# A change to a kernel

A Trainium2 kernel in Tile for eight cores. Each change is traced through the code before it is run; then its result is given, and at the end why.

## The kernel

This version passes the check below. Parts that the changes do not touch are left out, as marked.

~~~python
from contextlib import ExitStack
import concourse.bass as bass
import concourse.tile as tile
from concourse import mybir
BF = mybir.dt.bfloat16
F16 = mybir.dt.float16
F32 = mybir.dt.float32
U8 = mybir.dt.uint8
ALU = mybir.AluOpType
ACT = mybir.ActivationFunctionType
AX = mybir.AxisListType
ALL = [list(range(8))]
MAGIC = 1536.0
def input_shard_spec():
    q4 = ("core_b", "hbm")
    all8 = ("core_a", "core_b", "hbm")
    return {
        "x": ("core_a", None, None),
        "ctx_4096": ("core_a", None, None),
        "L0_attn_conv_w": (q4, None),
        "L0_attn_conv_b": (q4,),
        "L0_attn_Wx": (None, q4),
# ... lines 23 to 31 left out
def kernel(tc: tile.TileContext, ins: dict, outs: list) -> None:
    nc = tc.nc
    V, S, G, T = nc.vector, nc.scalar, nc.gpsimd, nc.tensor
# ... lines 35 to 39 left out
    P = es.enter_context(tc.sbuf_pool(name="P", bufs=1))
    X_es, O_es, SC_es, PRE_es = ExitStack(), ExitStack(), ExitStack(), ExitStack()
    XP = X_es.enter_context(tc.sbuf_pool(name="XP", bufs=1, side="right"))
    DR = es.enter_context(tc.tile_pool(name="DR", bufs=1, space=bass.MemoryType.DRAM))
# ... lines 44 to 46 left out
    def bank():
        return psA.tile([128, 512], F32, name="bank")
    def ybank():
        return psY.tile([128, 512], F32, name="ybank")
    def tbank(dt=BF):
        return psT.tile([128, 1024], dt, name="tbank")
    def bcast(stream, dst, src, pattern="R p f -> S p R f", kind="repeat"):
        with tc.collective(replica_groups=ALL, shared_outs=[dst], sems=1, stream=stream) as cc:
            inc = cc.remote_dma_broadcast_einops(dst, src, remote_sem=cc.sems[0], **{kind: pattern})
            cc.wait_inc(cc.sems[0], inc, acquire=[dst])
    ident = P.tile([128, 128], BF, name="ident")
    ident16 = P.tile([128, 128], F16, name="ident16")
    ones = P.tile([128, 128], BF, name="ones")
    mhalf = P.tile([128, 8], F32, name="mhalf")
    nmagic = P.tile([128, 1], F32, name="nmagic")
    qs_b = P.tile([128, 4], BF, name="qs_b")
    qs = P.tile([128, 4], F32, name="qs")
    qinv = P.tile([128, 4], F32, name="qinv")
    nzp = P.tile([128, 2], F32, name="nzp")
    s12 = P.tile([128, 1], F32, name="s12")
    s11 = P.tile([128, 1], F32, name="s11")
    A_sb = P.tile([128, 4, 16], F32, name="A_sb")
    vecs = P.tile([128, 12], F32, name="vecs")
    diagD = P.tile([128, 4, 128], BF, name="diagD")
    wdtT = P.tile([64, 4, 128], BF, name="wdtT")
    dtT = P.tile([64, 512], BF, name="dtT")
    bcn = P.tile([128, 4, 32], BF, name="bcn")
    CT = P.tile([16, 512], BF, name="CT")
    u = P.tile([128, 4, 512], BF, name="u")
    gate = P.tile([128, 4, 512], BF, name="gate")
    xo = P.tile([128, 1024], BF, name="xo")
    yrecv = [P.tile([128, 8, 128], BF, name=f"yrecv{c}") for c in range(4)]
    ys = [P.tile([128, 2, 512], BF, name=f"ys{i}") for i in range(2)]
    snds = {}
    def new_snd(tag):
        snds[tag] = P.tile([128, 2816], BF, name="snd_" + tag, tag="snd", bufs=2)
    ctxq = XP.tile([128, 8, 1024], BF, name="ctxq")
# ... lines 84 to 88 left out
    G.affine_select(out=ident[:], in_=ones[:], compare_op=ALU.is_equal, fill=0.0, base=0,
                    pattern=[[-1, 128]], channel_multiplier=1)
    S.preload_act_table_set("silu_and_others")
    PE_E, ACT_E, DVE_E, POOL_E, SP_E = (mybir.EngineType.PE, mybir.EngineType.Activation, mybir.EngineType.DVE,
                                        mybir.EngineType.Pool, mybir.EngineType.SP)
    def keep_warm(n):
        ps = bank()
        for _ in range(n):
            m = T.matmul(ps[:].rearrange("p (a t) -> p a t", a=4), ones[:], ones[:].unsqueeze(1).to_broadcast([128, 4, 128]), start=True, stop=True)
        return m
    RW_es, P2_es = ExitStack(), ExitStack()
    RW = RW_es.enter_context(tc.sbuf_pool(name="RW", bufs=1, side="right"))
    raw_g = RW.tile([128, 3, 1024], BF, name="raw_g", tag="gd", bufs=1)
    raw_u = RW.tile([128, 3, 1024], BF, name="raw_u")
    R2 = P2_es.enter_context(tc.sbuf_pool(name="PRE2", bufs=1, side="right"))
    xT = R2.tile([128, 8, 512], BF, name="xT")
    wTg = R2.tile([128, 4, 8, 128], BF, name="wTg")
    raw_o = R2.tile([128, 2048], BF, name="raw_o")
    craw67 = [R2.tile([128, 1024], BF, name=f"craw{k}") for k in (6, 7)]
    R = PRE_es.enter_context(tc.sbuf_pool(name="PRE", bufs=1))
    x_sb = R.tile([128, 4, 1024], BF, name="x_sb")
    xns = [R.tile([128, 1024], BF, name=f"xn{i}") for i in range(4)]
    dconv = R.tile([128, 2, 4, 128], BF, name="dconv")
    up = [R.tile([128, 516], BF, name=f"up{c}") for c in range(4)]
    wi = [R.tile([128, 1024], BF, name=f"wi{c}") for c in range(8)]
    wT = [R.tile([128, 8, 128], BF, name=f"wT{c}") for c in range(4)]
    craw = [R.tile([128, 1024], BF, name=f"craw{k}") for k in range(6)] + craw67
    acc = [R.tile([128, 512], F32, name=f"acc{c}") for c in range(2)]
# ... lines 117 to 119 left out
    def load_x(j):
        nc.sync.dma_start(out=x_sb[:, j, :], in_=x[0, j * 128:(j + 1) * 128, :])
    def load_wi(c):
        row = (c // 4) * 2048 + (c % 4) * 128
        nc.sync.dma_start(out=wi[c][:], in_=W_in[bass.ds(q * 512 + row, 128), :])
    def load_ctx(k):
        nc.sync.dma_start(out=craw[k][:], in_=ctx[0, k * 128:(k + 1) * 128, :])
    def load_gu(raw, nm):
        nc.sync.dma_start(out=raw[:, 0:2, :], in_=ins[nm][0:256, :].rearrange("(i p) k -> p i k", p=128))
        nc.sync.dma_start(out=raw[0:88, 2, :], in_=ins[nm][256:344, :])
    cw_b = R.tile([128, 4, 4], BF, name="cw_b")
    vec_b = R.tile([12, 128], BF, name="vec_b")
    wx_b = R.tile([96, 512], BF, name="wx_b")
    wdt_b = R.tile([128, 4, 64], BF, name="wdt_b")
    A_b = R.tile([128, 4, 16], BF, name="A_b")
    bcw_b = R.tile([128, 32], BF, name="bcw_b")
    dtw_b = R.tile([64, 1], BF, name="dtw_b")
# ... lines 137 to 164 left out
    def pow_rs(mv, pool, tag, s2=None):
        ve = pool.tile([128, 1], F32, name="ve" + tag)
        if s2 is None:
            V.tensor_scalar(ve[:], mv[:, 1:2], 1e-5, None, op0=ALU.add)
        else:
            V.tensor_scalar(ve[:], mv[:, 1:2], 1e-5, s2, op0=ALU.add, op1=ALU.mult)
        rs = pool.tile([128, 1], F32, name="rs" + tag)
        G.tensor_tensor(rs[:], ve[:], mhalf[:, 0:1], op=ALU.pow)
        return rs
    lst = [R.tile([128, 2, 6], F32, name=f"stx{j}") for j in range(4)]
    lmv = [R.tile([128, 2], F32, name=f"mvx{j}") for j in range(4)]
    lrs = [None] * 4
    a1 = R.tile([128, 4], F32, name="a1")
    def bn(j, i):
        V.bn_stats(lst[j][:, i, :], x_sb[:, j, i * 512:(i + 1) * 512])
    def fin(j):
        V.bn_aggr(lmv[j][:], lst[j][:])
        lrs[j] = pow_rs(lmv[j], R, f"x{j}")
    def norm_x(j):
        if j == 1:
            V.tensor_scalar(xns[j][:], x_sb[:, j, :], a1[:, 1:2], lrs[j][:], op0=ALU.add, op1=ALU.mult)
        else:
            V.tensor_scalar(xns[j][:], x_sb[:, j, :], lmv[j][:, 0:1], lrs[j][:], op0=ALU.subtract, op1=ALU.mult)
    def t_x(j, eng):
        pt = psY.tile([128, 1024], BF, name="ybank")
        for k in range(8):
            T.transpose(pt[:, k * 128:(k + 1) * 128], xns[j][:, k * 128:(k + 1) * 128], ident[:])
        return lambda: eng(xT[:, :, j * 128:(j + 1) * 128], pt[:].rearrange("p (k t) -> p k t", k=8))
    def t_wi(c, eng):
        pt = tbank()
        for k in range(8):
            T.transpose(pt[:, k * 128:(k + 1) * 128], wi[c][:, k * 128:(k + 1) * 128], ident[:])
        dst = wT[c][:] if c < 4 else wTg[:, c - 4, :, :]
        return lambda: eng(dst.rearrange("p k t -> p (k t)"), pt[:])
    pin = {}
    def inproj(c, hf):
        if hf == 0:
            pin[c] = bank()
        for k in range(8):
            T.matmul(pin[c][:, hf * 256:(hf + 1) * 256], wT[c][:, k, :], xT[:, k, hf * 256:(hf + 1) * 256],
                     start=(k == 0), stop=(k == 7))
    def evac_up(c, a=0, b=512):
        S.copy(up[c][:, 4 + a:4 + b], pin[c][:, a:b])
    for c in range(4):
# ... lines 209 to 220 left out
    lrs[1] = R.tile([128, 1], F32, name="rsx1")
# ... lines 222 to 237 left out
    ex2 = t_x(2, V.tensor_copy)
    G.affine_select(out=dconv[:], in_=cw_b[:, 2:4, :].unsqueeze(3).to_broadcast([128, 2, 4, 128]),
                    compare_op=ALU.is_equal, fill=0.0, base=0, pattern=[[0, 2], [0, 4], [-1, 128]], channel_multiplier=1)
    ex2()
    norm_x(3)
    V.tensor_copy(qs[:], qs_b[:])
    V.reciprocal(qinv[:], qs[:])
    V.tensor_scalar(nzp[:, 0:1], qs[:, 1:2], -1.0, None, op0=ALU.mult)
    V.tensor_scalar(nzp[:, 1:2], qs[:, 3:4], -1.0, None, op0=ALU.mult)
    inproj(0, 0)
    ew3 = t_wi(3, V.tensor_copy)
    ex3 = t_x(3, V.tensor_copy)
    ew3()
    ex3()
    inproj(1, 0)
    wxT = R.tile([128, 4, 96], BF, name="wxT")
    pt = tbank()
    T.transpose(pt[:, 0:12], vec_b[:], ident[0:12, 0:12])
    for c in range(4):
        T.transpose(pt[:, 128 + c * 96:128 + (c + 1) * 96], wx_b[:, c * 128:(c + 1) * 128], ident[0:96, 0:96])
    V.tensor_copy(vecs[:], pt[:, 0:12])
    S.copy(wxT[:].rearrange("p c t -> p (c t)"), pt[:, 128:512])
    evac_up(0, 0, 256)
    inproj(2, 0)
    evac_up(1, 0, 256)
    inproj(3, 0)
    cw = R.tile([128, 2, 4], F32, name="cw")
    V.tensor_copy(cw[:], cw_b[:, 0:2, :])
    def conv_v(c, a):
        o = acc[c][:, a:a + 256]
        V.tensor_scalar(o, up[c][:, 1 + a:257 + a], cw[:, c, 0:1], None, op0=ALU.mult)
        for k in range(1, 4):
            V.scalar_tensor_tensor(o, up[c][:, 1 + k + a:257 + k + a], cw[:, c, k:k + 1], o, op0=ALU.mult, op1=ALU.add)
    conv_v(0, 0)
    conv_v(1, 0)
    inproj(0, 1)
    evac_up(0, 256, 512)
    conv_v(0, 256)
    inproj(1, 1)
    evac_up(1, 256, 512)
    conv_v(1, 256)
    V.tensor_mul(s12[:], qs[:, 0:1], qs[:, 2:3])
    V.tensor_mul(s11[:], qs[:, 0:1], qs[:, 0:1])
    def ctx_quant(k):
        q8 = R.tile([128, 1024], U8, name="q8c", bufs=2)
        G.tensor_scalar(q8[:], craw[k][:], qinv[:, 2:3], qs[:, 3:4], op0=ALU.mult, op1=ALU.add)
        G.tensor_scalar(ctxq[:, k, :], q8[:], 1.0, nzp[:, 1:2], op0=ALU.mult, op1=ALU.add)
    def silu_u(c, src):
        S.activation(u[:, c, :], src, ACT.Silu, bias=vecs[:, c:c + 1])
    def conv_pe(c):
        pc = ybank()
        for k in range(4):
            T.matmul(pc[:], dconv[:, c - 2, k, :], up[c][:, 1 + k:513 + k], start=(k == 0), stop=(k == 3))
        return pc
    def absmax(am, i, p, w):
        V.tensor_reduce(am[0:w, i:i + 1], p, axis=AX.X, op=ALU.max, apply_absolute_value=True)
    def scale_fin(am, n, w, tag):
        if n > 1:
            V.tensor_reduce(am[0:w, n:n + 1], am[0:w, 0:n], axis=AX.X, op=ALU.max)
        a = am[0:w, n:n + 1] if n > 1 else am[0:w, 0:1]
        sw = RW.tile([128, 1], F32, name="sw" + tag)
        V.tensor_scalar(sw[0:w, :], a, 1.0 / 127.0, 1e-8, op0=ALU.mult, op1=ALU.max)
        iw = RW.tile([128, 1], F32, name="iw" + tag)
        V.reciprocal(iw[0:w, :], sw[0:w, :])
        return sw, iw
    GU = ((0, 128), (128, 128), (256, 88))
    DCH = ((0, 1024), (1024, 2048), (2048, 2752))
    am_g = [RW.tile([128, 1], F32, name=f"amg{i}") for i in range(3)]
    am_u = [RW.tile([128, 1], F32, name=f"amu{i}") for i in range(3)]
    am_d = RW.tile([128, 8], F32, name="amd")
    scales = {}
    def absmax_gu(raw, am, i):
        absmax(am[i], 0, raw[0:GU[i][1], i, :], GU[i][1])
    def quant_g(i):
        r0, w = GU[i]
        sw, iw = scale_fin(am_g[i], 1, w, f"g{i}")
        t16 = R.tile([128, 1024], F16, name="t16", bufs=2)
        V.tensor_scalar(t16[0:w, :], raw_g[0:w, i, :], iw[0:w, :], MAGIC, op0=ALU.mult, op1=ALU.add)
        V.tensor_scalar(raw_g[0:w, i, :], t16[0:w, :], MAGIC, sw[0:w, :], op0=ALU.subtract, op1=ALU.mult)
    ctx_quant(0)
    G.affine_select(out=diagD[:], in_=vecs[:, 8:12].unsqueeze(2).to_broadcast([128, 4, 128]),
                    compare_op=ALU.is_equal, fill=0.0, base=0, pattern=[[0, 4], [-1, 128]], channel_multiplier=1)
    for k in range(1, 4):
        ctx_quant(k)
    inproj(2, 1)
    evac_up(2)
    inproj(3, 1)
    evac_up(3)
    pc2 = conv_pe(2)
    pc3 = conv_pe(3)
    silu_u(0, acc[0][:])
    silu_u(2, pc2[:])
    silu_u(1, acc[1][:])
    silu_u(3, pc3[:])
    absmax_gu(raw_g, am_g, 0)
    absmax_gu(raw_g, am_g, 1)
    pw = bank()
    def pw_mm(i, c):
        for j in range(4):
            T.matmul(pw[:, j * 96:(j + 1) * 96], u[:, c, j * 128:(j + 1) * 128], wxT[:, c, :],
                     start=(i == 0 and j == 0), stop=(i == 3 and j == 3))
    pw_mm(0, 0)
    eg = t_wi(4, S.copy)
# ... lines 341 to 344 left out
    part = R.tile([128, 384], BF, name="part")
    V.tensor_copy(part[:], pw[:, 0:384])
    recv = R.tile([128, 8, 384], BF, name="recv")
# ... lines 348 to 350 left out
    for c in range(5, 8):
        t_wi(c, S.copy)()
    def gate_mm(c, ps, k0=0, k1=8):
        for k in range(k0, k1):
            T.matmul(ps[:], wTg[:, c, k, :], xT[:, k, :], start=(k == 0), stop=(k == 7))
    def gate_silu(c, ps):
        return S.activation(gate[:, c, :], ps[:], ACT.Silu)
    pg0, pg1 = bank(), bank()
# ... lines 359 to 363 left out
    pt = tbank()
    for c in range(4):
        T.transpose(pt[0:64, c * 128:(c + 1) * 128], wdt_b[:, c, :], ident[:])
    bcw = R2.tile([128, 32], F32, name="bcw")
    V.tensor_copy(bcw[:], bcw_b[:])
    dtw = R.tile([64, 1], F32, name="dtw")
    V.tensor_copy(dtw[:], dtw_b[:])
    V.tensor_scalar(wdtT[:].rearrange("p c t -> p (c t)"), pt[0:64, 0:512], dtw[:], None, op0=ALU.mult)
    V.tensor_copy(A_sb[:], A_b[:])
    V.tensor_copy(ident16[:], ident[:])
    pss = bank()
    for r in range(4):
        T.matmul(pss[:, 0:384], ident[:], recv[:, bass.ds(b4 + r, 1), :].rearrange("p a t -> p (a t)"),
                 start=(r == 0), stop=(r == 3))
    gate_mm(1, pg1)
    pss3 = pss[:, 0:384].rearrange("p (j f) -> p j f", j=4)
    sq = R2.tile([128, 4, 96], F32, name="sq")
    S.activation(sq[:].rearrange("p j f -> p (j f)"), pss[:, 0:384], ACT.Square)
    gate_silu(1, pg1)
    ms = R2.tile([128, 12], F32, name="ms")
    V.tensor_reduce(ms[:, 0:4], sq[:, :, 0:64], axis=AX.X, op=ALU.add)
    V.tensor_scalar(ms[:, 0:4], ms[:, 0:4], 1.0 / 64, 1e-6, op0=ALU.mult, op1=ALU.add)
    rss = R2.tile([128, 12], F32, name="rss")
    G.tensor_tensor(rss[:, 0:4], ms[:, 0:4], mhalf[:, 0:4], op=ALU.pow)
    V.tensor_reduce(ms[:, 4:12].rearrange("p (j h) -> p j h", j=4),
                    sq[:, :, 64:96].rearrange("p j (h n) -> p j h n", h=2), axis=AX.X, op=ALU.add)
    V.tensor_scalar(ms[:, 4:12], ms[:, 4:12], 1.0 / 16, 1e-6, op0=ALU.mult, op1=ALU.add)
    G.tensor_tensor(rss[:, 4:12], ms[:, 4:12], mhalf[:], op=ALU.pow)
    absmax_gu(raw_u, am_u, 0)
    dtn = R2.tile([128, 4, 64], BF, name="dtn")
    V.tensor_tensor(dtn[:], pss3[:, :, 0:64], rss[:, 0:4].unsqueeze(2).to_broadcast([128, 4, 64]), op=ALU.mult)
    ptd = tbank()
    for j in range(4):
        T.transpose(ptd[0:64, j * 128:(j + 1) * 128], dtn[:, j, :], ident[:])
    V.tensor_copy(dtT[:], ptd[0:64, 0:512])
    PRE_es.close()
    WG = es.enter_context(tc.sbuf_pool(name="WG", bufs=1, reuse_waits="tile"))
    SC = SC_es.enter_context(tc.sbuf_pool(name="SC", bufs=1, reuse_waits="tile"))
    dB = SC.tile([128, 4, 16, 128], BF, name="dB")
    dl = [SC.tile([128, 512], F32, name=f"dl{c}") for c in range(4)]
    duT = [SC.tile([128, 4, 128], BF, name=f"duT{c}") for c in range(4)]
    Cb = SC.tile([128, 16, 512], BF, name="Cb")
    wg = WG.tile([128, 8, 8 * 344], BF, name="wg")
    def delta_mm(c, ps):
        T.matmul(ps[:], wdtT[:, c, :], dtT[:], start=True, stop=True)
        return ps
    def softplus(c, ps):
        S.activation(dl[c][:], ps[:], ACT.Softplus, bias=vecs[:, 4 + c:5 + c])
    def make_du(c, eng):
        du = SC.tile([128, 512], BF, name=f"du{c}", tag="du", bufs=1)
        eng.tensor_tensor(du[:], dl[c][:], u[:, c, :], op=ALU.mult)
        return du
    def trans_du(c, du):
        pt = tbank()
        for j in range(4):
            T.transpose(pt[:, j * 128:(j + 1) * 128], du[:, j * 128:(j + 1) * 128], ident[:])
        return duT[c][:].rearrange("p j d -> p (j d)"), pt[:, 0:512]
    S.preload_act_table_set("softplus")
    softplus(0, delta_mm(0, psT.tile([128, 512], F32, name="tbank")))
    S.preload_act_table_set("exp_and_others")
    sc = R2.tile([128, 4, 2, 16], F32, name="sc")
# ... lines 425 to 428 left out
    for j in range(4):
        T.transpose(ptc[0:16, j * 128:(j + 1) * 128], bcn[:, j, 16:32], ident[:])
    for n0, n1 in ((1, 2), (2, 4), (4, 8), (8, 12), (12, 16)):
        for j in range(4):
            G.affine_select(out=dB[:, j, n0:n1, :],
                            in_=bcn[:, j, n0:n1].unsqueeze(2).to_broadcast([128, n1 - n0, 128]),
                            compare_op=ALU.is_equal, fill=0.0, base=0,
                            pattern=[[0, n1 - n0], [-1, 128]], channel_multiplier=1)
    for j in range(4):
        V.tensor_scalar(dB[:, j, 0, :], ident[:], bcn[:, j, 0:1], None, op0=ALU.mult)
    V.tensor_copy(CT[:], ptc[0:16, 0:512])
    du = make_du(0, V)
    V.tensor_copy(*trans_du(0, du))
    cdram = DR.tile([16, 512], BF, name="cdram")
    nc.sync.dma_start(out=cdram[:], in_=CT[:])
    for n0 in range(0, 16, 4):
        nc.sync.dma_start(out=Cb[:, n0:n0 + 4, :], in_=cdram[n0:n0 + 4, :].partition_broadcast(128))
    nc.sync.dma_start(out=raw_o[:], in_=ins["L0_attn_W_out"][:, :])
    load_ctx(6)
    load_ctx(7)
    nc.sync.dma_start(out=xo[:], in_=x[0, bass.ds(q * 128, 128), :])
    ms_all.__exit__(None, None, None)
    py = [None] * 4
    hs, hcs, exps, pool_mult = {}, {}, {}, {}
    def step(c, n):
        if n == 0:
            py[c] = ybank()
            T.matmul(py[c][:], diagD[:, c, :], u[:, c, :], start=True, stop=False)
        pb = bank()
        if c < 3:
            T.matmul(pb[:, 0:256].rearrange("p (a t) -> p a t", a=2), ident[:], ones[:].unsqueeze(1).to_broadcast([128, 2, 128]), start=True, stop=True)
        for j in range(4):
            T.matmul(pb[:, j * 128:(j + 1) * 128], duT[c][:, j, :], dB[:, j, n, :], start=True, stop=True)
        dA = SC.tile([128, 512], F32, name=f"dA{c}_{n}", tag="dA", bufs=5)
        exps[c, n] = S.activation(dA[:], dl[c][:], ACT.Exp, scale=A_sb[:, c, n:n + 1])
        h = SC.tile([128, 512], BF, name=f"h{c}_{n}", tag="h", bufs=6)
        V.tensor_tensor_scan(h[:], dA[:], pb[:], 0.0, op0=ALU.mult, op1=ALU.add)
        hs[c, n] = h
    def times_c(c, n, eng):
        hC = SC.tile([128, 512], BF, name=f"hC{c}_{n}", tag="hC", bufs=3)
        pool_mult[c, n] = eng.tensor_tensor(hC[:], hs[c, n][:], Cb[:, n, :], op=ALU.mult)
        hcs[c, n] = hC
    def add_y(c, n):
        T.matmul(py[c][:], ident[:], hcs[c, n][:], start=False, stop=(n == 15))
    def finish_c(c):
        y = ys[c % 2]
        yv = y[:, bass.ds(pid // 4, 1), :].rearrange("p a t -> p (a t)")
        if c >= 2:
            V.scalar_tensor_tensor(yv, py[c][:], 0.5, gate[:, c, :], op0=ALU.mult, op1=ALU.mult)
        else:
            V.tensor_tensor(yv, py[c][:], gate[:, c, :], op=ALU.mult)
        bcast("y", yrecv[c][:], y[:].rearrange("p a (s t) -> p (a s) t", s=4), "R p S f -> S p R f", "rearrange")
    gps = {}
    def gate_part(c, k0):
        if k0 == 0:
            gps[c] = psT.tile([128, 512], F32, name="tbank")
        gate_mm(c, gps[c], k0, k0 + 4)
    th = [R2.tile([128, 512], BF, name=f"th{i}") for i in range(2)]
    def gate_tanh(c):
        S.activation(th[c - 2][:], gps[c][:], ACT.Tanh, scale=0.5)
    def gate_fin(c):
        V.scalar_tensor_tensor(gate[:, c, :], th[c - 2][:], 1.0, gps[c][:], op0=ALU.add, op1=ALU.mult)
    dps = {}
    def deltas():
        for c in (1, 2):
            dps[c] = delta_mm(c, psT.tile([128, 512], F32, name="tbank"))
        dps[3] = delta_mm(3, ybank())
    def visit():
        S.preload_act_table_set("softplus")
        for c in range(1, 4):
            softplus(c, dps[c])
        S.preload_act_table_set("exp_and_others")
    q8w = RW.tile([128, 1024], mybir.dt.int8, name="q8w")
    raw_d = []
    def quant1(raw, w, kk, key):
        S.activation(q8w[0:w, 0:kk], raw, ACT.Copy, scale=scales[key][1][0:w, :])
    def quant2(raw, w, kk, key):
        S.activation(raw, q8w[0:w, 0:kk], ACT.Copy, scale=scales[key][0][0:w, :])
    def trans_gu(raw, tag, i):
        if i == 0:
            new_snd(tag)
        r0, w = GU[i]
        pt = tbank()
        for k in range(8):
            T.transpose(pt[:, k * 128:k * 128 + w], raw[0:w, i, k * 128:(k + 1) * 128], ident[0:w, 0:w])
        sv = snds[tag][:, 0:2752].rearrange("p (k o) -> p k o", k=8)
        return lambda: S.copy(sv[:, :, r0:r0 + w], pt[:].rearrange("p (k o) -> p k o", k=8)[:, :, 0:w])
    def trans_o(k0):
        if k0 == 0:
            new_snd("o")
        pt = tbank()
        for k in range(8):
            T.transpose(pt[:, k * 128:(k + 1) * 128], raw_o[:, (k0 + k) * 128:(k0 + k + 1) * 128], ident[:])
        return lambda: S.copy(snds["o"][:, k0 * 128:(k0 + 8) * 128], pt[:])
    q8r = R2.tile([128, 1024], U8, name="q8r")
    def ctx_a(k):
        S.activation(q8r[:], craw[k][:], ACT.Identity, bias=qs[:, 3:4], scale=qinv[:, 2:3])
    def ctx_b(k):
        S.activation(ctxq[:, k, :], q8r[:], ACT.Identity, bias=nzp[:, 1:2])
    def load_d():
        raw_d.append(RW.tile([128, 3072], BF, name="raw_d", tag="gd", bufs=1))
        nc.sync.dma_start(out=raw_d[0][:, 0:2752], in_=ins["L0_ffn_w_down"][:, :])
    def trans_d(k0):
        if k0 == 0:
            new_snd("d")
            G.memset(snds["d"][64:128, 21 * 128:22 * 128], 0.0)
        sd = snds["d"]
        pt = tbank()
        nk = min(8, 22 - k0)
        for k in range(nk):
            w = min(128, 2752 - (k0 + k) * 128)
            T.transpose(pt[0:w, k * 128:(k + 1) * 128], raw_d[0][:, (k0 + k) * 128:(k0 + k) * 128 + w], ident[:])
        if k0 + nk == 22:
            S.copy(sd[:, k0 * 128:21 * 128], pt[:, 0:(nk - 1) * 128])
            S.copy(sd[0:64, 21 * 128:22 * 128], pt[0:64, (nk - 1) * 128:nk * 128])
        else:
            S.copy(sd[:, k0 * 128:(k0 + nk) * 128], pt[:, 0:nk * 128])
    def u_scales():
        for i, (r0, w) in enumerate(GU):
            if i > 0:
                absmax_gu(raw_u, am_u, i)
            scales["u", i] = scale_fin(am_u[i], 1, w, f"u{i}")
    holder = {}
    def open_out():
        P2_es.close()
        O = O_es.enter_context(tc.sbuf_pool(name="O", bufs=1, side="right", reuse_waits="tile"))
        holder["wout"] = O.tile([128, 8, 16, 128], BF, name="wout")
    def send_wout():
        wout_f = holder["wout"][:].rearrange("p r k o -> p r (k o)")
        with tc.issue_after(pool_mult[2, 5].ins):
            bcast("wo", wout_f, snds["o"][:, 0:2048])
    def send_wg():
        with tc.issue_after(pool_mult[1, 6].ins):
            bcast("wg", wg[:], snds["g"][:, 0:2752])
    po = []
    def open_po():
        for hf in range(2):
            po.append(bank())
        for hf in range(2):
            T.matmul(po[hf][:], ident[:], xo[:, hf * 512:(hf + 1) * 512], start=True, stop=False)
    def out_proj(c, lo=0, hi=8):
        for i in range(lo, hi):
            hf, s = divmod(i, 4)
            m = T.matmul(po[hf][:].rearrange("p (r o) -> p r o", r=4),
                         yrecv[c][:, bass.ds(b4 + s, 1), :].rearrange("p a t -> p (a t)"),
                         holder["wout"][:, 4 * hf:4 * hf + 4, s * 4 + c, :], start=False, stop=(c == 3 and s == 3))
        return m
    dus = {}
    def du_a(c):
        dus[c] = make_du(c, G)
    def du_b(c):
        (V.tensor_copy if c == 1 else S.copy)(*tds[c])
    tds = {}
    def du_t(c):
        tds[c] = trans_du(c, dus[c])
    later = {}
    def put(key, f):
        later[key] = f()
    def run(key):
        later.pop(key)()
    acts = {}
    def at(c, n, f, *a):
        acts.setdefault((c, n), []).append(lambda: f(*a))
    def quant_u(i, f):
        w = GU[i][1]
        f(raw_u[0:w, i, :], w, 1024, ("u", i))
    for g in (2, 3):
        for i in range(2):
            at(0, 2 * g - 3 + i, gate_part, g, 4 * i)
        at(0, 2 * g, gate_tanh, g)
        at(0, 2 * g + 2, gate_fin, g)
    at(0, 10, deltas)
    at(0, 11, visit)
    at(0, 12, du_a, 1)
    at(0, 14, du_t, 1)
    at(0, 15, du_b, 1)
    at(0, 9, u_scales)
    for i in range(3):
        at(1, 1 + 2 * i, put, f"g{i}", lambda i=i: trans_gu(raw_g, "g", i))
        at(1, 3 + 2 * i, run, f"g{i}")
    for i in range(2):
        at(1, 7 + 2 * i, put, f"o{i}", lambda i=i: trans_o(8 * i))
        at(1, 9 + 2 * i, run, f"o{i}")
    at(1, 6, du_a, 2)
    at(1, 9, du_t, 2)
    at(1, 13, du_b, 2)
    at(1, 14, ctx_a, 6)
    at(2, 0, ctx_b, 6)
    at(2, 1, ctx_a, 7)
    at(2, 3, ctx_b, 7)
    at(2, 1, du_a, 3)
    at(2, 4, du_t, 3)
    at(2, 6, du_b, 3)
    at(2, 5, open_out)
    at(2, 7, send_wout)
    for i in range(3):
        k = 39 + 4 * i
        at(*divmod(k, 16), quant_u, i, quant1)
        at(*divmod(k + 2, 16), quant_u, i, quant2)
        at(*divmod(k + 3, 16), put, f"u{i}", lambda i=i: trans_gu(raw_u, "u", i))
        at(*divmod(k + 5, 16), run, f"u{i}")
    at(3, 2, open_po)
    at(3, 6, load_d)
    for c in range(3):
        for i in range(4):
            at(3, 4 + 4 * c + i, out_proj, c, 2 * i, 2 * i + 2)
    on_dve = {(0, 10), (0, 14), (1, 7), (2, 2), (2, 10), (3, 2), (3, 8), (3, 14), (3, 15)}
    LAG = 3
    with tc.manual_schedule(engines={PE_E, ACT_E, DVE_E}):
        for i in range(64 + LAG):
            c, n = divmod(i, 16)
            if i < 64:
                for f in acts.get((c, n), ()):
                    f()
                step(c, n)
                if c == 0 and 5 <= n < 8:
                    times_c(0, n - 5, V)
                if not (c == 0 and n < 3):
                    times_c(c, n, V if (c, n) in on_dve else G)
                if (c, n) == (1, 8):
                    send_wg()
            if 6 <= i < 9:
                add_y(0, i - 6)
            if i >= LAG + 3:
                add_y(*divmod(i - LAG, 16))
            if n == 4 and 0 < c < 4:
                finish_c(c - 1)
        finish_c(3)
        S.preload_act_table_set("silu_and_others")
    SC_es.close()
    ms_post = tc.manual_schedule(engines={PE_E, ACT_E, DVE_E, POOL_E})
    ms_post.__enter__()
    for i, (a, b) in enumerate(DCH):
        absmax(am_d, i, raw_d[0][:, a:b], 128)
    scales["d"] = scale_fin(am_d, 3, 128, "d")
    keep_warm(9)
    out_proj(3)
    keep_warm(8)
    WU = es.enter_context(tc.sbuf_pool(name="WU", bufs=1, reuse_waits="tile"))
    wu = WU.tile([128, 8, 2752], BF, name="wu", offset=0)
    bcast("wu", wu[:], snds["u"][:, 0:2752])
    Q = es.enter_context(tc.sbuf_pool(name="Q", bufs=1, reuse_waits="tile"))
    def transpose_rows(src, nblk, dt, idt, evac):
        for k0 in range(0, nblk, 8):
            nk = min(8, nblk - k0)
            pt = tbank(dt)
            for k in range(nk):
                T.transpose(pt[:, k * 128:(k + 1) * 128], src[:, (k0 + k) * 128:(k0 + k + 1) * 128], idt[:])
            m = nk // 2 * 128
            evac(V, k0 * 128, pt[:, 0:m], m)
            evac(S, k0 * 128 + m, pt[:, m:nk * 128], nk * 128 - m)
    x1 = Q.tile([128, 1024], F32, name="x1")
    st = Q.tile([128, 2, 6], F32, name="st2")
    for hf in range(2):
        V.bn_stats(st[:, hf, :], po[hf][:])
    mv = Q.tile([128, 2], F32, name="mv2")
    V.bn_aggr(mv[:], st[:])
    rs = pow_rs(mv, Q, "2", s11[:])
    a, b = DCH[0]
    quant1(raw_d[0][:, a:b], 128, b - a, "d")
    quant2(raw_d[0][:, a:b], 128, b - a, "d")
    q8d = Q.tile([128, 1024], mybir.dt.int8, name="q8d")
# ... lines 691 to 694 left out
    nb2 = Q.tile([128, 2], F32, name="nb2")
    V.tensor_scalar(nb2[:, 1:2], mv[:, 0:1], -1.0, None, op0=ALU.mult)
    V.tensor_scalar(nb2[:, 0:1], nb2[:, 1:2], rs[:], qs[:, 1:2], op0=ALU.mult, op1=ALU.add)
    xq8 = Q.tile([128, 1024], U8, name="xq8")
    xq = Q.tile([128, 1024], BF, name="xq", tag="xi")
    V.tensor_scalar(xq8[:, 0:512], po[0][:], rs[:], nb2[:, 0:1], op0=ALU.mult, op1=ALU.add)
    S.activation(xq8[:, 512:1024], po[1][:], ACT.Identity, bias=nb2[:, 0:1], scale=rs[:])
    V.tensor_scalar(xq[:, 0:512], xq8[:, 0:512], qs[:, 1:2], None, op0=ALU.subtract)
    S.activation(xq[:, 512:1024], xq8[:, 512:1024], ACT.Identity, bias=nzp[:, 0:1])
    for hf in range(2):
        S.copy(x1[:, hf * 512:(hf + 1) * 512], po[hf][:])
    xqT = Q.tile([128, 1024], BF, name="xqT", tag="xT")
    def evac_plain(dst):
        def f(eng, o, src, w):
            (V.tensor_copy if eng is V else S.copy)(dst[:, o:o + w], src)
        return f
    def evac_magic(dst):
        def f(eng, o, src, w):
            if eng is V:
                V.tensor_scalar(dst[:, o:o + w], src, MAGIC, None, op0=ALU.subtract)
            else:
                S.activation(dst[:, o:o + w], src, ACT.Identity, bias=nmagic[:])
        return f
    transpose_rows(xq, 8, BF, ident, evac_plain(xqT))
    xx = Q.tile([128, 1032], F32, name="x2")
    halves = (xx[:, 0:512], xx[:, 516:1028])
    mm = Q.tile([128, 4], F32, name="mm")
    st = Q.tile([128, 2, 6], F32, name="st3")
    for hf in range(2):
        ps = bank()
        for k in range(8):
            m = T.matmul(ps[:], xqT[:, k * 128:(k + 1) * 128], ctxq[:, k, hf * 512:(hf + 1) * 512], start=(k == 0), stop=(k == 7))
        xh = halves[hf]
        V.scalar_tensor_tensor(xh, ps[:], s12[:], x1[:, hf * 512:(hf + 1) * 512], op0=ALU.mult, op1=ALU.add)
        V.bn_stats(st[:, hf, :], xh)
        if hf == 0:
            V.tensor_reduce(xx[:, 1028:1029], xh, axis=AX.X, op=ALU.max)
            V.tensor_reduce(xx[:, 515:516], xh, axis=AX.X, op=ALU.min)
    for k0 in (0, 8, 16):
        trans_d(k0)
    keep_warm(10)
    mv = Q.tile([128, 2], F32, name="mv3")
    V.bn_aggr(mv[:], st[:])
    rs = pow_rs(mv, Q, "3")
    c3 = Q.tile([128, 4], F32, name="c3")
    V.tensor_reduce(mm[:, 0:1], xx[:, 516:1029], axis=AX.X, op=ALU.max)
    V.tensor_reduce(mm[:, 1:2], xx[:, 515:1028], axis=AX.X, op=ALU.min)
    V.tensor_scalar(c3[:, 0:1], mv[:, 0:1], -1.0, None, op0=ALU.mult)
    V.tensor_scalar(c3[:, 1:2], rs[:], 1.0 / 127.0, None, op0=ALU.mult)
    O_es.close()
    RW_es.close()
    X_es.close()
    O2 = es.enter_context(tc.sbuf_pool(name="O2", bufs=1, side="right", reuse_waits="tile"))
    wd = O2.tile([128, 8, 22 * 128], BF, name="wd")
    bcast("wd", wd[:], snds["d"][:])
    def q_scale(amax, tag):
        sx = Q.tile([128, 1], F32, name="sx" + tag)
        V.tensor_scalar(sx[:], amax, 1.0 / 127.0, 1e-8, op0=ALU.mult, op1=ALU.max)
        ix = Q.tile([128, 1], F32, name="ix" + tag)
        V.reciprocal(ix[:], sx[:])
        return sx, ix
    V.tensor_tensor(mm[:, 2:3], mv[:, 0:1], mm[:, 1:2], op=ALU.subtract)
    V.scalar_tensor_tensor(mm[:, 3:4], mm[:, 0:1], mv[:, 0:1], mm[:, 2:3], op0=ALU.subtract, op1=ALU.max)
    sx = Q.tile([128, 1], F32, name="sx3")
    V.tensor_scalar(sx[:], mm[:, 3:4], c3[:, 1:2], 1e-8, op0=ALU.mult, op1=ALU.max)
    ix = Q.tile([128, 1], F32, name="ix3")
    V.reciprocal(ix[:], sx[:])
    a3 = Q.tile([128, 2], F32, name="a3")
    V.tensor_tensor(a3[:, 0:1], rs[:], ix[:], op=ALU.mult)
    V.tensor_scalar(a3[:, 1:2], c3[:, 0:1], a3[:, 0:1], MAGIC, op0=ALU.mult, op1=ALU.add)
    x16 = Q.tile([128, 1024], F16, name="x16")
    V.tensor_scalar(x16[:, 0:512], halves[0], a3[:, 0:1], a3[:, 1:2], op0=ALU.mult, op1=ALU.add)
    S.activation(x16[:, 512:1024], halves[1], ACT.Identity, bias=a3[:, 1:2], scale=a3[:, 0:1])
    xiT = Q.tile([128, 1024], BF, name="xiT", tag="xT")
    transpose_rows(x16, 8, F16, ident16, evac_magic(xiT))
    h = O2.tile([128, 2752], BF, name="hh")
    hm = Q.tile([128, 9], F32, name="hm")
    nh = 0
    for r in range(8):
        pg = bank()
        for k in range(8):
            T.matmul(pg[:, 0:344], xiT[:, k * 128:(k + 1) * 128], wg[:, r, k * 344:(k + 1) * 344], start=(k == 0), stop=(k == 7))
        sgm = Q.tile([128, 344], F32, name="sgm", bufs=2)
        S.activation(sgm[:], pg[:, 0:344], ACT.Silu, scale=sx[:])
        for a, b in (((0, 256), (256, 344)) if r == 7 else ((0, 344),)):
            pu = bank()
            for k in range(8):
                m = T.matmul(pu[:, a:b], xiT[:, k * 128:(k + 1) * 128], wu[:, r, k * 344 + a:k * 344 + b],
                             start=(k == 0), stop=(k == 7))
            hv = h[:, r * 344 + a:r * 344 + b]
            V.scalar_tensor_tensor(hv, pu[:, a:b], sx[:], sgm[:, a:b], op0=ALU.mult, op1=ALU.mult)
            V.tensor_reduce(hm[:, nh:nh + 1], hv, axis=AX.X, op=ALU.max, apply_absolute_value=True)
            nh += 1
    keep_warm(6)
    am = Q.tile([128, 1], F32, name="am4")
    V.tensor_reduce(am[:], hm[:], axis=AX.X, op=ALU.max)
    sh, ih = q_scale(am[:], "4")
    h16 = O2.tile([128, 2816], F16, name="h16")
    G.memset(h16[:, 2752:2816], MAGIC)
    for a, b in DCH:
        V.tensor_scalar(h16[:, a:b], h[:, a:b], ih[:], MAGIC, op0=ALU.mult, op1=ALU.add)
    hT = O2.tile([128, 22 * 128], BF, name="hT")
    transpose_rows(h16, 22, F16, ident16, evac_magic(hT))
    ms_post.__exit__(None, None, None)
    og = WU.tile([128, 4, 8, 256], BF, name="og", offset=0)
    o = Q.tile([128, 1024], BF, name="o", tag="xi")
# ... lines 801 to 815 left out
~~~

## The check

Each version is built for the chip and then run in the instruction-level simulator with its race detector on. The run must end, and the outputs must be finite and agree with the reference within bounds. A version can fail by a data race, a semaphore race, a deadlock, NaN or inf, wrong values, a read of memory that it has not written, or a refusal by the build. The simulator fills memory that was never written with NaN and refuses most reads of bytes that still belong to an earlier tile. Tile gives a tile its slot at its first write; tiles of one tag take their slots in the order in which the code first writes them, while other ready work may be reordered; a deadlock over slots is found when the kernel is built. The race detector takes semaphore waits and drains, with what follows from them, as order. Queue order serves between TensorE's matmuls and transposes, except in the row-tile case below; on another engine it does not order a compute instruction's write after an earlier compute instruction's read, whatever the distance. It also counts as data races, when nothing orders them, two engines on one PSUM bank and 32-partition quadrant, reads included; two matmuls from different row tiles of one tiling mode into one bank and quadrant; and two Pool instructions in which different Q7 cores both read or both write the same 16 partitions, the cores being counted from each operand's start partition. A wait on an engine's compute instruction covers its earlier compute instructions. Most reads of SBUF or PSUM bytes last written under another tensor's name are refused, padding included.

## Change 1, to the kernel above

~~~diff
--- before.py
+++ after.py
@@ -2,6 +2,7 @@
 import concourse.bass as bass
 import concourse.tile as tile
 from concourse import mybir
+from concourse.dve_ops import TENSOR_TENSOR_REDUCE_ADD_MAX
 BF = mybir.dt.bfloat16
 F16 = mybir.dt.float16
 F32 = mybir.dt.float32
@@ -244,38 +245,42 @@
     V.reciprocal(qinv[:], qs[:])
     V.tensor_scalar(nzp[:, 0:1], qs[:, 1:2], -1.0, None, op0=ALU.mult)
     V.tensor_scalar(nzp[:, 1:2], qs[:, 3:4], -1.0, None, op0=ALU.mult)
+    cw = R.tile([128, 2, 4], F32, name="cw")
+    V.tensor_copy(cw[:], cw_b[:, 0:2, :])
     inproj(0, 0)
+    evac_up(0, 0, 256)
     ew3 = t_wi(3, V.tensor_copy)
     ex3 = t_x(3, V.tensor_copy)
     ew3()
     ex3()
     inproj(1, 0)
+    evac_up(1, 0, 256)
     wxT = R.tile([128, 4, 96], BF, name="wxT")
     pt = tbank()
     T.transpose(pt[:, 0:12], vec_b[:], ident[0:12, 0:12])
     for c in range(4):
         T.transpose(pt[:, 128 + c * 96:128 + (c + 1) * 96], wx_b[:, c * 128:(c + 1) * 128], ident[0:96, 0:96])
+    S.copy(wxT[:].rearrange("p c t -> p (c t)"), pt[:, 128:512])
+    def conv_v(c, a, k):
+        o = acc[c][:, a:a + 256]
+        if k == 0:
+            V.tensor_scalar(o, up[c][:, 1 + a:257 + a], cw[:, c, 0:1], None, op0=ALU.mult)
+        else:
+            V.scalar_tensor_tensor(o, up[c][:, 1 + k + a:257 + k + a], cw[:, c, k:k + 1], o, op0=ALU.mult, op1=ALU.add)
+    conv_v(0, 0, 0)
+    conv_v(0, 0, 1)
     V.tensor_copy(vecs[:], pt[:, 0:12])
-    S.copy(wxT[:].rearrange("p c t -> p (c t)"), pt[:, 128:512])
-    evac_up(0, 0, 256)
+    conv_v(0, 0, 2)
+    conv_v(1, 0, 0)
+    conv_v(0, 0, 3)
+    for k in (1, 2, 3):
+        conv_v(1, 0, k)
     inproj(2, 0)
-    evac_up(1, 0, 256)
     inproj(3, 0)
-    cw = R.tile([128, 2, 4], F32, name="cw")
-    V.tensor_copy(cw[:], cw_b[:, 0:2, :])
-    def conv_v(c, a):
-        o = acc[c][:, a:a + 256]
-        V.tensor_scalar(o, up[c][:, 1 + a:257 + a], cw[:, c, 0:1], None, op0=ALU.mult)
-        for k in range(1, 4):
-            V.scalar_tensor_tensor(o, up[c][:, 1 + k + a:257 + k + a], cw[:, c, k:k + 1], o, op0=ALU.mult, op1=ALU.add)
-    conv_v(0, 0)
-    conv_v(1, 0)
     inproj(0, 1)
     evac_up(0, 256, 512)
-    conv_v(0, 256)
     inproj(1, 1)
     evac_up(1, 256, 512)
-    conv_v(1, 256)
     V.tensor_mul(s12[:], qs[:, 0:1], qs[:, 2:3])
     V.tensor_mul(s11[:], qs[:, 0:1], qs[:, 0:1])
     def ctx_quant(k):
@@ -314,6 +319,9 @@
         t16 = R.tile([128, 1024], F16, name="t16", bufs=2)
         V.tensor_scalar(t16[0:w, :], raw_g[0:w, i, :], iw[0:w, :], MAGIC, op0=ALU.mult, op1=ALU.add)
         V.tensor_scalar(raw_g[0:w, i, :], t16[0:w, :], MAGIC, sw[0:w, :], op0=ALU.subtract, op1=ALU.mult)
+    absmax_gu(raw_g, am_g, 0)
+    for c, k in ((0, 0), (0, 1), (1, 0), (0, 2), (1, 1), (0, 3), (1, 2), (1, 3)):
+        conv_v(c, 256, k)
     ctx_quant(0)
     G.affine_select(out=diagD[:], in_=vecs[:, 8:12].unsqueeze(2).to_broadcast([128, 4, 128]),
                     compare_op=ALU.is_equal, fill=0.0, base=0, pattern=[[0, 4], [-1, 128]], channel_multiplier=1)
@@ -329,7 +337,6 @@
     silu_u(2, pc2[:])
     silu_u(1, acc[1][:])
     silu_u(3, pc3[:])
-    absmax_gu(raw_g, am_g, 0)
     absmax_gu(raw_g, am_g, 1)
     pw = bank()
     def pw_mm(i, c):
@@ -368,9 +375,6 @@
     V.tensor_copy(bcw[:], bcw_b[:])
     dtw = R.tile([64, 1], F32, name="dtw")
     V.tensor_copy(dtw[:], dtw_b[:])
-    V.tensor_scalar(wdtT[:].rearrange("p c t -> p (c t)"), pt[0:64, 0:512], dtw[:], None, op0=ALU.mult)
-    V.tensor_copy(A_sb[:], A_b[:])
-    V.tensor_copy(ident16[:], ident[:])
     pss = bank()
     for r in range(4):
         T.matmul(pss[:, 0:384], ident[:], recv[:, bass.ds(b4 + r, 1), :].rearrange("p a t -> p (a t)"),
@@ -389,12 +393,21 @@
                     sq[:, :, 64:96].rearrange("p j (h n) -> p j h n", h=2), axis=AX.X, op=ALU.add)
     V.tensor_scalar(ms[:, 4:12], ms[:, 4:12], 1.0 / 16, 1e-6, op0=ALU.mult, op1=ALU.add)
     G.tensor_tensor(rss[:, 4:12], ms[:, 4:12], mhalf[:], op=ALU.pow)
-    absmax_gu(raw_u, am_u, 0)
+    am_h = RW.tile([128, 4], F32, name="amh")
+    def amu_half(i):
+        V.tensor_reduce(am_h[:, i:i + 1], raw_u[:, i // 2, i % 2 * 512:i % 2 * 512 + 512], axis=AX.X, op=ALU.max,
+                        apply_absolute_value=True)
+    V.tensor_scalar(wdtT[:].rearrange("p c t -> p (c t)"), pt[0:64, 0:512], dtw[:], None, op0=ALU.mult)
+    V.tensor_copy(A_sb[:], A_b[:])
+    V.tensor_copy(ident16[:], ident[:])
+    keep_warm(2)
     dtn = R2.tile([128, 4, 64], BF, name="dtn")
     V.tensor_tensor(dtn[:], pss3[:, :, 0:64], rss[:, 0:4].unsqueeze(2).to_broadcast([128, 4, 64]), op=ALU.mult)
     ptd = tbank()
     for j in range(4):
         T.transpose(ptd[0:64, j * 128:(j + 1) * 128], dtn[:, j, :], ident[:])
+    keep_warm(2)
+    amu_half(0)
     V.tensor_copy(dtT[:], ptd[0:64, 0:512])
     PRE_es.close()
     WG = es.enter_context(tc.sbuf_pool(name="WG", bufs=1, reuse_waits="tile"))
@@ -434,11 +447,15 @@
                             in_=bcn[:, j, n0:n1].unsqueeze(2).to_broadcast([128, n1 - n0, 128]),
                             compare_op=ALU.is_equal, fill=0.0, base=0,
                             pattern=[[0, n1 - n0], [-1, 128]], channel_multiplier=1)
+    keep_warm(4)
     for j in range(4):
         V.tensor_scalar(dB[:, j, 0, :], ident[:], bcn[:, j, 0:1], None, op0=ALU.mult)
+    du = make_du(0, V)
+    tdu = trans_du(0, du)
+    keep_warm(2)
     V.tensor_copy(CT[:], ptc[0:16, 0:512])
-    du = make_du(0, V)
-    V.tensor_copy(*trans_du(0, du))
+    V.tensor_copy(*tdu)
+    amu_half(1)
     cdram = DR.tile([16, 512], BF, name="cdram")
     nc.sync.dma_start(out=cdram[:], in_=CT[:])
     for n0 in range(0, 16, 4):
@@ -474,10 +491,11 @@
         y = ys[c % 2]
         yv = y[:, bass.ds(pid // 4, 1), :].rearrange("p a t -> p (a t)")
         if c >= 2:
-            V.scalar_tensor_tensor(yv, py[c][:], 0.5, gate[:, c, :], op0=ALU.mult, op1=ALU.mult)
+            last_y = V.scalar_tensor_tensor(yv, py[c][:], 0.5, gate[:, c, :], op0=ALU.mult, op1=ALU.mult)
         else:
-            V.tensor_tensor(yv, py[c][:], gate[:, c, :], op=ALU.mult)
+            last_y = V.tensor_tensor(yv, py[c][:], gate[:, c, :], op=ALU.mult)
         bcast("y", yrecv[c][:], y[:].rearrange("p a (s t) -> p (a s) t", s=4), "R p S f -> S p R f", "rearrange")
+        return last_y
     gps = {}
     def gate_part(c, k0):
         if k0 == 0:
@@ -545,7 +563,9 @@
             S.copy(sd[:, k0 * 128:(k0 + nk) * 128], pt[:, 0:nk * 128])
     def u_scales():
         for i, (r0, w) in enumerate(GU):
-            if i > 0:
+            if i == 0:
+                V.tensor_tensor(am_u[0][:], am_h[:, 0:1], am_h[:, 1:2], op=ALU.max)
+            else:
                 absmax_gu(raw_u, am_u, i)
             scales["u", i] = scale_fin(am_u[i], 1, w, f"u{i}")
     holder = {}
@@ -558,7 +578,7 @@
         with tc.issue_after(pool_mult[2, 5].ins):
             bcast("wo", wout_f, snds["o"][:, 0:2048])
     def send_wg():
-        with tc.issue_after(pool_mult[1, 6].ins):
+        with tc.issue_after(pool_mult[0, 9].ins):
             bcast("wg", wg[:], snds["g"][:, 0:2752])
     po = []
     def open_po():
@@ -592,26 +612,26 @@
     def quant_u(i, f):
         w = GU[i][1]
         f(raw_u[0:w, i, :], w, 1024, ("u", i))
-    for g in (2, 3):
-        for i in range(2):
-            at(0, 2 * g - 3 + i, gate_part, g, 4 * i)
-        at(0, 2 * g, gate_tanh, g)
-        at(0, 2 * g + 2, gate_fin, g)
+    for i in range(3):
+        at(0, 2 + 2 * i, put, f"g{i}", lambda i=i: trans_gu(raw_g, "g", i))
+        at(0, 4 + 2 * i, run, f"g{i}")
+    at(0, 9, u_scales)
     at(0, 10, deltas)
-    at(0, 11, visit)
+    at(0, 12, visit)
     at(0, 12, du_a, 1)
     at(0, 14, du_t, 1)
     at(0, 15, du_b, 1)
-    at(0, 9, u_scales)
-    for i in range(3):
-        at(1, 1 + 2 * i, put, f"g{i}", lambda i=i: trans_gu(raw_g, "g", i))
-        at(1, 3 + 2 * i, run, f"g{i}")
+    for g in (2, 3):
+        for i in range(2):
+            at(1, 4 * g - 8 + i, gate_part, g, 4 * i)
+        at(1, 4 * g - 5, gate_tanh, g)
+        at(1, 4 * g - 3, gate_fin, g)
+    at(1, 6, du_a, 2)
+    at(1, 8, du_t, 2)
+    at(1, 12, du_b, 2)
     for i in range(2):
-        at(1, 7 + 2 * i, put, f"o{i}", lambda i=i: trans_o(8 * i))
-        at(1, 9 + 2 * i, run, f"o{i}")
-    at(1, 6, du_a, 2)
-    at(1, 9, du_t, 2)
-    at(1, 13, du_b, 2)
+        at(1, 9 + 2 * i, put, f"o{i}", lambda i=i: trans_o(8 * i))
+        at(1, 11 + 2 * i, run, f"o{i}")
     at(1, 14, ctx_a, 6)
     at(2, 0, ctx_b, 6)
     at(2, 1, ctx_a, 7)
@@ -628,12 +648,12 @@
         at(*divmod(k + 3, 16), put, f"u{i}", lambda i=i: trans_gu(raw_u, "u", i))
         at(*divmod(k + 5, 16), run, f"u{i}")
     at(3, 2, open_po)
-    at(3, 6, load_d)
+    at(1, 10, load_d)
     for c in range(3):
         for i in range(4):
             at(3, 4 + 4 * c + i, out_proj, c, 2 * i, 2 * i + 2)
-    on_dve = {(0, 10), (0, 14), (1, 7), (2, 2), (2, 10), (3, 2), (3, 8), (3, 14), (3, 15)}
-    LAG = 3
+    on_dve = {(0, 4), (0, 8), (0, 13), (1, 7), (2, 2), (3, 2), (3, 14), (3, 15)}
+    LAG = 4
     with tc.manual_schedule(engines={PE_E, ACT_E, DVE_E}):
         for i in range(64 + LAG):
             c, n = divmod(i, 16)
@@ -641,27 +661,23 @@
                 for f in acts.get((c, n), ()):
                     f()
                 step(c, n)
-                if c == 0 and 5 <= n < 8:
-                    times_c(0, n - 5, V)
-                if not (c == 0 and n < 3):
-                    times_c(c, n, V if (c, n) in on_dve else G)
-                if (c, n) == (1, 8):
+                times_c(c, n, V if (c, n) in on_dve else G)
+                if (c, n) == (0, 10):
                     send_wg()
-            if 6 <= i < 9:
-                add_y(0, i - 6)
-            if i >= LAG + 3:
+            if i >= LAG:
                 add_y(*divmod(i - LAG, 16))
-            if n == 4 and 0 < c < 4:
+            if n == 5 and 0 < c < 4:
                 finish_c(c - 1)
-        finish_c(3)
+        last_y = finish_c(3)
         S.preload_act_table_set("silu_and_others")
     SC_es.close()
     ms_post = tc.manual_schedule(engines={PE_E, ACT_E, DVE_E, POOL_E})
     ms_post.__enter__()
-    for i, (a, b) in enumerate(DCH):
-        absmax(am_d, i, raw_d[0][:, a:b], 128)
+    with tc.issue_after(last_y.ins):
+        for i, (a, b) in enumerate(DCH):
+            absmax(am_d, i, raw_d[0][:, a:b], 128)
     scales["d"] = scale_fin(am_d, 3, 128, "d")
-    keep_warm(9)
+    keep_warm(7)
     out_proj(3)
     keep_warm(8)
     WU = es.enter_context(tc.sbuf_pool(name="WU", bufs=1, reuse_waits="tile"))
@@ -678,6 +694,8 @@
             evac(V, k0 * 128, pt[:, 0:m], m)
             evac(S, k0 * 128 + m, pt[:, m:nk * 128], nk * 128 - m)
     x1 = Q.tile([128, 1024], F32, name="x1")
+    is12 = Q.tile([128, 1], F32, name="is12")
+    V.reciprocal(is12[:], s12[:])
     st = Q.tile([128, 2, 6], F32, name="st2")
     for hf in range(2):
         V.bn_stats(st[:, hf, :], po[hf][:])
@@ -701,8 +719,6 @@
     S.activation(xq8[:, 512:1024], po[1][:], ACT.Identity, bias=nb2[:, 0:1], scale=rs[:])
     V.tensor_scalar(xq[:, 0:512], xq8[:, 0:512], qs[:, 1:2], None, op0=ALU.subtract)
     S.activation(xq[:, 512:1024], xq8[:, 512:1024], ACT.Identity, bias=nzp[:, 0:1])
-    for hf in range(2):
-        S.copy(x1[:, hf * 512:(hf + 1) * 512], po[hf][:])
     xqT = Q.tile([128, 1024], BF, name="xqT", tag="xT")
     def evac_plain(dst):
         def f(eng, o, src, w):
@@ -716,47 +732,46 @@
                 S.activation(dst[:, o:o + w], src, ACT.Identity, bias=nmagic[:])
         return f
     transpose_rows(xq, 8, BF, ident, evac_plain(xqT))
+    for hf in range(2):
+        S.activation(x1[:, hf * 512:(hf + 1) * 512], po[hf][:], ACT.Copy, scale=is12[:])
     xx = Q.tile([128, 1032], F32, name="x2")
     halves = (xx[:, 0:512], xx[:, 516:1028])
-    mm = Q.tile([128, 4], F32, name="mm")
+    mm = Q.tile([128, 8], F32, name="mm")
     st = Q.tile([128, 2, 6], F32, name="st3")
     for hf in range(2):
         ps = bank()
         for k in range(8):
             m = T.matmul(ps[:], xqT[:, k * 128:(k + 1) * 128], ctxq[:, k, hf * 512:(hf + 1) * 512], start=(k == 0), stop=(k == 7))
         xh = halves[hf]
-        V.scalar_tensor_tensor(xh, ps[:], s12[:], x1[:, hf * 512:(hf + 1) * 512], op0=ALU.mult, op1=ALU.add)
+        V.custom_op(TENSOR_TENSOR_REDUCE_ADD_MAX, out=xh, in0=ps[:], in1=x1[:, hf * 512:(hf + 1) * 512], s0=-3.0e38, s1=s12[:],
+                    accum_out=mm[:, hf:hf + 1])
         V.bn_stats(st[:, hf, :], xh)
         if hf == 0:
-            V.tensor_reduce(xx[:, 1028:1029], xh, axis=AX.X, op=ALU.max)
             V.tensor_reduce(xx[:, 515:516], xh, axis=AX.X, op=ALU.min)
     for k0 in (0, 8, 16):
         trans_d(k0)
     keep_warm(10)
     mv = Q.tile([128, 2], F32, name="mv3")
     V.bn_aggr(mv[:], st[:])
-    rs = pow_rs(mv, Q, "3")
+    ve = Q.tile([128, 1], F32, name="ve3")
+    V.tensor_scalar(ve[:], mv[:, 1:2], 1e-5, None, op0=ALU.add)
+    rs = Q.tile([128, 1], F32, name="rs3")
+    G.tensor_tensor(rs[:], ve[:], mhalf[:, 0:1], op=ALU.pow)
     c3 = Q.tile([128, 4], F32, name="c3")
-    V.tensor_reduce(mm[:, 0:1], xx[:, 516:1029], axis=AX.X, op=ALU.max)
-    V.tensor_reduce(mm[:, 1:2], xx[:, 515:1028], axis=AX.X, op=ALU.min)
+    V.tensor_reduce(mm[:, 2:3], xx[:, 515:1028], axis=AX.X, op=ALU.min)
+    V.tensor_tensor(mm[:, 3:4], mm[:, 0:1], mm[:, 1:2], op=ALU.max)
     V.tensor_scalar(c3[:, 0:1], mv[:, 0:1], -1.0, None, op0=ALU.mult)
-    V.tensor_scalar(c3[:, 1:2], rs[:], 1.0 / 127.0, None, op0=ALU.mult)
+    V.tensor_tensor(mm[:, 3:4], mv[:, 0:1], mm[:, 3:4], op=ALU.subtract)
+    V.tensor_scalar(c3[:, 1:2], rs[:], -1.0 / 127.0, None, op0=ALU.mult)
     O_es.close()
     RW_es.close()
     X_es.close()
     O2 = es.enter_context(tc.sbuf_pool(name="O2", bufs=1, side="right", reuse_waits="tile"))
     wd = O2.tile([128, 8, 22 * 128], BF, name="wd")
     bcast("wd", wd[:], snds["d"][:])
-    def q_scale(amax, tag):
-        sx = Q.tile([128, 1], F32, name="sx" + tag)
-        V.tensor_scalar(sx[:], amax, 1.0 / 127.0, 1e-8, op0=ALU.mult, op1=ALU.max)
-        ix = Q.tile([128, 1], F32, name="ix" + tag)
-        V.reciprocal(ix[:], sx[:])
-        return sx, ix
-    V.tensor_tensor(mm[:, 2:3], mv[:, 0:1], mm[:, 1:2], op=ALU.subtract)
-    V.scalar_tensor_tensor(mm[:, 3:4], mm[:, 0:1], mv[:, 0:1], mm[:, 2:3], op0=ALU.subtract, op1=ALU.max)
+    V.tensor_scalar(mm[:, 4:5], mm[:, 2:3], mv[:, 0:1], mm[:, 3:4], op0=ALU.subtract, op1=ALU.min)
     sx = Q.tile([128, 1], F32, name="sx3")
-    V.tensor_scalar(sx[:], mm[:, 3:4], c3[:, 1:2], 1e-8, op0=ALU.mult, op1=ALU.max)
+    V.tensor_scalar(sx[:], mm[:, 4:5], c3[:, 1:2], 1e-8, op0=ALU.mult, op1=ALU.max)
     ix = Q.tile([128, 1], F32, name="ix3")
     V.reciprocal(ix[:], sx[:])
     a3 = Q.tile([128, 2], F32, name="a3")
@@ -768,7 +783,7 @@
     xiT = Q.tile([128, 1024], BF, name="xiT", tag="xT")
     transpose_rows(x16, 8, F16, ident16, evac_magic(xiT))
     h = O2.tile([128, 2752], BF, name="hh")
-    hm = Q.tile([128, 9], F32, name="hm")
+    hm = Q.tile([128, 10], F32, name="hm")
     nh = 0
     for r in range(8):
         pg = bank()
@@ -776,7 +791,7 @@
             T.matmul(pg[:, 0:344], xiT[:, k * 128:(k + 1) * 128], wg[:, r, k * 344:(k + 1) * 344], start=(k == 0), stop=(k == 7))
         sgm = Q.tile([128, 344], F32, name="sgm", bufs=2)
         S.activation(sgm[:], pg[:, 0:344], ACT.Silu, scale=sx[:])
-        for a, b in (((0, 256), (256, 344)) if r == 7 else ((0, 344),)):
+        for a, b in (((0, 176), (176, 280), (280, 344)) if r == 7 else ((0, 344),)):
             pu = bank()
             for k in range(8):
                 m = T.matmul(pu[:, a:b], xiT[:, k * 128:(k + 1) * 128], wu[:, r, k * 344 + a:k * 344 + b],
@@ -786,9 +801,11 @@
             V.tensor_reduce(hm[:, nh:nh + 1], hv, axis=AX.X, op=ALU.max, apply_absolute_value=True)
             nh += 1
     keep_warm(6)
-    am = Q.tile([128, 1], F32, name="am4")
-    V.tensor_reduce(am[:], hm[:], axis=AX.X, op=ALU.max)
-    sh, ih = q_scale(am[:], "4")
+    hmj = Q.tile([128, 10], F32, name="hmj")
+    sh = Q.tile([128, 1], F32, name="sx4")
+    V.tensor_scalar(hmj[:], hm[:], 1.0 / 127.0, 1e-8, op0=ALU.mult, op1=ALU.max, accum_out=sh[:])
+    ih = Q.tile([128, 1], F32, name="ix4")
+    V.reciprocal(ih[:], sh[:])
     h16 = O2.tile([128, 2816], F16, name="h16")
     G.memset(h16[:, 2752:2816], MAGIC)
     for a, b in DCH:
~~~

### Trace

1. The diff, hunk by hunk.
 - An import of `TENSOR_TENSOR_REDUCE_ADD_MAX`.
 - `cw`, `evac_up(0/1, 0, 256)` and `conv_v` are reordered; `conv_v` takes a tap index. Touches `pin` banks, `up`, `acc`, one `tbank`.
 - `absmax_gu(raw_g, am_g, 0)` moves earlier, followed by second-half conv taps.
 - `wdtT`, `A_sb`, `ident16` move later; `am_h`, `amu_half`, `keep_warm` are added.
 - `make_du(0)` and `trans_du(0)` now precede the `CT` copy.
 - `finish_c` returns `last_y`; `u_scales` merges two halves.
 - `send_wg` moves to (0,10), after `pool_mult[0, 9]`; the acts table is rearranged; `load_d` goes to (1,10).
 - `on_dve` changes, `LAG` is 4, the delayed first multiplies go, and `finish_c` runs at n == 5.
 - Tail: `issue_after(last_y.ins)`, `is12`, scaled `x1`, custom op, new `mm` arithmetic, three pieces at r == 7, `accum_out=sh`.

2. Conv. Does any tap read unwritten columns? Tap 3 with a=0 reads `up[c][:, 4:260]`, which `evac_up(c, 0, 256)` writes as 4:260. With a=256 the last tap reads 260:516, written by the second evacuation. Columns 1:4 were read before too; their fill lies in left-out lines. Taps run 0,1,2,3 for each accumulator in both halves: for a=256, c=0 appears as 0,1,2,3 and c=1 as 0,1,2,3. `silu_u` follows all of them. The second `inproj` half starts a new group in the same bank; by the Trainium skill's PSUM page `first_mm` clears bits and not data, so the closed first half survives.

3. Moved preparation. `wdtT` reads `pt` and `dtw`; between the transposes and that read `pt` is not rebound (`ptd` is another name). It still precedes `PRE_es.close()`, so `A_b` and `dtw` are alive. `delta_mm(0)` comes later. `ptc` now stays live across `trans_du(0)`: two transposed tiles. `deltas` already holds `dps[1]` and `dps[2]` in tbanks together, so at least two slots exist. The delta tile's slot is released by `softplus(0)`, earlier on ScalarE. No cycle.

4. `amu_half(0)` reads `raw_u[:, 0, 0:512]`, `amu_half(1)` `raw_u[:, 0, 512:1024]`. Chunk 0 has w=128, so all partitions are real. `u_scales` at (0,9) takes the maximum of both columns before `scale_fin`, and `quant_u` first runs at (2,7). The value equals the old one.

5. `hC` with `bufs=3` and `LAG = 4`: does a multiply wait for an add that waits for it? Multiply i takes the slot of i-3, whose reader `add_y(i-3)` is issued in trip i+1. On Pool the multiply simply waits. On VectorE, under manual order, PE must reach `add_y(i-3)` without anything later on VectorE.
 - i=4: PE in trip 5 needs `pb(5)`; earlier scans free its bank. `add_y(1)` needs `hC` 1 from Pool, which needs `h` 1 and `Cb`. Released.
 - i=13: trip 14 first does `du_t(1)`, fed by Pool's `du_a(1)` and by a tbank freed in `visit` on ScalarE. Neither needs multiply 13.
 - i=23: trip 24 does `du_t(2)`; `gps[2]` was released by `gate_fin(2)` at (1,5), before multiply (1,7). `gps[3]` waits for (1,9), but only one slot is wanted here.
 - i=50: `open_po` holds two banks. At least four bank slots exist, since `pin[0..3]` live together; `pb(51)` then needs scan 49, ahead of multiply 50.
 - i=62, 63: `add_y(59)` follows `out_proj(2, 6, 8)` and `pb(63)`, which needs scan 61; `add_y(60)` comes in trip 64, which has no step.
 No cycle closes. `h` with six slots needs multiply i-6, further back than any of these.

6. `py` banks. `add_y(0,15)` occurs at i=19 and `finish_c(0)` at i=21, after it. `py[1]` is taken at i=16 while `py[0]` lives; `dps[3]`'s ybank was released in `visit` at (0,12). Two slots serve, as `py[0]` beside `dps[3]` already required. The last loop trips reach i=67, so `add_y(3,15)` precedes `finish_c(3)`.

7. Gate and tbank order. At (1,9) `gate_fin(3)` frees the slot for `trans_o(0)`, whose copy is at (1,11), just before the second put. If the second put had instead to take `du_t(2)`'s slot, `du_b(2)` on ScalarE at (1,12) waits only for `exp(1,11)`, whose `dA` slot needs scan 22. No cycle. Gates 2 and 3 finish at (1,5) and (1,9), well before `finish_c(2)` at (3,5) and before `open_out` closes `R2` at (2,5).

8. `raw_g`, `raw_d` and `snd`. Transposes of `raw_g` are at (0,2), (0,4), (0,6); the tag's second tile `raw_d` is written at (1,10), after them. `quant_g` allocates `t16` in `R`, so its left-out calls lie before `PRE_es.close()`. The copies into `snds["g"]` are at (0,4), (0,6), (0,8), before the broadcast at (0,10). `(0, 9)` is not in `on_dve`, so its instruction is on Pool like the old (1,6). The u buffer at (2,10) reuses g's slot behind the broadcast's dependency. All cores run the same collective order.

9. Tail arithmetic. `x1` becomes po/s12; (ps + x1)·s12 gives the old sum if the custom op adds, scales by `s1` and takes a maximum from `s0`, as its name and arguments indicate; its body is not printed. It has one PSUM tensor input, which the VectorE rule permits. `mm[2]` is the minimum, `mm[3]` mean minus maximum, `mm[4]` their lesser, i.e. -amax; times -rs/127 that is amax·rs/127. `mm[4]`, new column, is written before use. Column 1028 of `xx` is no longer read in printed lines. The min range 515:1028 is fully written.

10. `hm` has ten columns: seven plus three, and 176+104+64 = 344. `hmj` scales nonnegative values; with the accumulator reducing by `op1` max, `sh` equals the old scale. The Trainium skill does not say which operation it uses. `last_y` is a VectorE instruction and the bracketed absmax calls are VectorE.

11. Space at the `O` period, bytes: P 39488, WG 44032, SC 65536, XP 16384, RW 13984, O 32768 give 212192 from printed tiles; `am_h` adds 32, making 212224 against about 212,800. The left-out allocations prevent an exact total, but growth is one 32-byte tile. `Q` grows by 64 and has about 2 KiB spare.

12. Weighing: no certain fault. The riskiest access is the `hC` slot reuse under `LAG = 4`; it closes because `add_y(*divmod(i - LAG, 16))` on PE never needs the blocked multiply. Residual doubt sits in the custom op and `accum_out` semantics. The forecast is a pass.

Verdict before the run: it passes the check (chance of passing: 82 in 100).

### Result

The version passed the check.

## Why change 1 passed

A near version read memory that it had not written, or went out of bounds:

~~~text
concourse.bass_interp.WorkerFailure: Worker process crashed during simulation: 1 (exit code 1), 2 (exit code 1), 3 (exit code 1), 4 (exit code 1), 5 (exit code 1), 6 (exit code 1), 7 (exit code 1), 8 (exit code 1)
Worker 1 raised RuntimeError: Attempt to read data for sbuf tensor dl1_697 (id: 127) accessed memory that's potentially conflicting with
- acc1_198 (line 117, id: 70)
- cw_b_201 (line 131, id: 71)
- vec_b_202 (line 132, id: 72)
- wx_b_203 (line 133, 
~~~

From that version to this one:

~~~diff
--- before.py
+++ after.py
@@ -619,6 +619,6 @@
     at(0, 10, deltas)
     at(0, 12, visit)
-    at(0, 11, du_a, 1)
-    at(0, 13, du_t, 1)
+    at(0, 12, du_a, 1)
+    at(0, 14, du_t, 1)
     at(0, 15, du_b, 1)
     for g in (2, 3):
~~~

The easiest place to break is the order of writer and reader of `dl[1]`. `softplus(1)`, called only from `visit`, writes it, and `make_du(1, G)`, called by `du_a(1)`, reads it. The change moves the writer with `at(0, 12, visit)`, where the earlier kernel had it at (0, 11), and `at(0, 12, du_a, 1)` stays.

Both now stand in the same trip. `acts.setdefault((c, n), []).append(...)` keeps them in the order of registration, and `for f in acts.get((c, n), ())` runs them so; the `visit` line comes first. The softplus write is therefore traced before the Pool multiply that reads it, and Tile makes the read wait.

The near version has `at(0, 11, du_a, 1)` with `visit` still at (0, 12), so the read is traced one trip before any write of `dl[1]`. Its message names `dl1_697` and tiles such as `acc1_198` and `cw_b_201`. Those belong to the pool that `PRE_es.close()` ended, and by the message `dl[1]`, a tile of `SC`, lies on bytes that were theirs.

The deciding rule comes from the check, and the message shows it: most reads of bytes that still belong to an earlier tile are refused, this one among them. What a chip would compute there is not run; the code suggests a wrong `du` for c = 1.

The trace in hindsight. The forecast was right, but its reasons miss the narrowest point. One numbered step is misstated: step 9 calls `mm[4]` the lesser of `mm[2]` and `mm[3]`, but the code first subtracts the mean from `mm[2]` (`op0=ALU.subtract, op1=ALU.min`); its conclusion, -amax, holds. Step 5 decided the slot question: multiply i reuses the slot of i-3, whose add falls in trip i+1, and that holds for 4, 13, 23, 50, 62 and 63. The other two VectorE multiplies, 8 and 34, were not listed; trips 9 and 35 give PE no extra action, so they close as well. Step 5 says `du_t(1)` is "fed by Pool's du_a(1)", yet no step asks who writes `dl[1]` before `du_a(1)` reads it.

The pass settles the doubts left open in steps 9 and 10 on the custom op and `accum_out`, for the simulator only. Steps 2, 8 and 11 lean in part on left-out lines, as they state.

To carry over. When a change shifts actions in a hand-written schedule table, list the writer and first reader of each tile they pass; where both fall in one trip, check that the writer is registered first.
